# Value-weight PSUM banks and start-up order on PE and ACT, one extra Pool wait, and the order of slot turns in the last half iteration

A Trainium2 kernel in raw Bass, reviewed for correctness before it was run.

## The reference

~~~python
import numpy as np
import jax
import jax.numpy as jnp
def _softmax(x, axis=-1):
    return jax.nn.softmax(x, axis=axis)
def _gelu(x):
    return jax.nn.gelu(x, approximate=True)
def _silu(x):
    return jax.nn.silu(x)
def _sigmoid(x):
    return jax.nn.sigmoid(x)
def _layernorm(x, axis=-1, eps=1e-05):
    m = jnp.mean(x, axis=axis, keepdims=True)
    v = jnp.var(x, axis=axis, keepdims=True)
    return (x - m) / jnp.sqrt(v + eps)
def _scatter_add(tgt, idx, src, axis=0):
    return tgt.at[idx].add(src)
def _segment_sum(src, seg, n):
    return jax.ops.segment_sum(src, seg, n)
kernel_name = 'mk_flamingo_gated_d1_seqx_r4_d47246'
def setup_inputs(seed: int=0):
    np.random.seed(seed)
    _w = jnp.asarray
    def _rec_inputs():
        import jax
        import jax.numpy as jnp
        _rk = jax.random.key(seed)
        x = -9.806e-05 + 1 * jax.random.normal(jax.random.fold_in(_rk, 1), (4, 1024, 256), jnp.float32)
        _lenS = 1024 - jax.random.randint(jax.random.fold_in(_rk, 7), (4,), 0, max(1, 1024 // 4) + 1, jnp.int32)
        _lenS2 = 64 - jax.random.randint(jax.random.fold_in(_rk, 8), (4,), 0, max(1, 64 // 4) + 1, jnp.int32)
        _ctx_1024P = jax.random.normal(jax.random.fold_in(_rk, 11), (4, 16, 256), jnp.float32)
        _ctx_1024c = jax.random.dirichlet(jax.random.fold_in(_rk, 511), 0.3 * jnp.ones((16,), jnp.float32), (4, 64))
        _ctx_1024t = jnp.einsum('bsk,bkd->bsd', _ctx_1024c, _ctx_1024P)
        _ctx_1024t = _ctx_1024t * jax.lax.rsqrt(jnp.mean(jnp.square(_ctx_1024t)) + 1e-12) * 0.953939
        ctx_1024 = -1.52775e-05 + 0.999936 * (_ctx_1024t + 0.3 * jax.random.normal(jax.random.fold_in(_rk, 611), (4, 64, 256), jnp.float32))
        _g = jax.random.normal(jax.random.fold_in(_rk, 9001), (2, 1), jnp.float32)
        _g = jnp.sign(_g) * jnp.maximum(jnp.abs(_g), 1.0) + (_g == 0) * 1.0
        g_xattn = _g[0]
        g_ffn = _g[1]
        return (x, ctx_1024, g_xattn, g_ffn)
    x, ctx_1024, g_xattn, g_ffn = _rec_inputs()
    def _L0_xattn_setup():
        import jax, jax.numpy as jnp
        import numpy as np
        D = 256
        NUM_ITERS = 3
        EPS = 1e-06
        SCALE = D ** (-0.5)
        def rmsnorm(x, w, eps=EPS):
            return x * jax.lax.rsqrt(jnp.mean(x * x, axis=-1, keepdims=True) + eps) * w
        def gru_cell(x, h, wih, whh, bih, bhh):
            gx = x @ wih.T + bih
            gh = h @ whh.T + bhh
            xr, xz, xn = jnp.split(gx, 3, axis=-1)
            hr, hz, hn = jnp.split(gh, 3, axis=-1)
            r = jax.nn.sigmoid(xr + hr)
            z = jax.nn.sigmoid(xz + hz)
            n = jnp.tanh(xn + r * hn)
            return (1.0 - z) * n + z * h
        key = jax.random.key(seed)
        ks = jax.random.split(key, 8)
        B, K, M, d = (8, 64, 1024, D)
        w_std = d ** (-0.5)
        return {'slots': jax.random.normal(ks[0], (B, K, d), jnp.float32), 'P': jax.random.normal(ks[1], (B, M, d), jnp.float32), 'Wq': jax.random.normal(ks[2], (d, d), jnp.float32) * w_std, 'Wk': jax.random.normal(ks[3], (d, d), jnp.float32) * w_std, 'Wv': jax.random.normal(ks[4], (d, d), jnp.float32) * w_std, 'gru_wih': jax.random.normal(ks[5], (3 * d, d), jnp.float32) * w_std, 'gru_whh': jax.random.normal(ks[6], (3 * d, d), jnp.float32) * w_std, 'gru_bih': jnp.zeros((3 * d,), jnp.float32), 'gru_bhh': jnp.zeros((3 * d,), jnp.float32), 'slot_norm_w': jnp.ones((d,), jnp.float32), 'input_norm_w': jnp.ones((d,), jnp.float32)}
    _L0_xattn_all = _L0_xattn_setup()
    _L0_xattn_in = {k: v for k, v in _L0_xattn_all.items() if k in ('Wq', 'Wk', 'Wv', 'gru_wih', 'gru_whh', 'gru_bih', 'gru_bhh', 'slot_norm_w', 'input_norm_w')}
    del _L0_xattn_all
    def _L0_ffn_setup():
        import jax, jax.numpy as jnp
        import numpy as np
        import math
        E = 16
        TOP_K = 2
        D = 256
        F = 1024
        SH = 512
        key = jax.random.key(seed)
        ks = jax.random.split(key, 10)
        s = lambda k, shape, fan: jax.random.normal(k, shape, jnp.float32) / np.sqrt(fan)
        return {'x': jax.random.normal(ks[0], (32, 64, D), jnp.float32), 'gate_w': s(ks[1], (E, D), D), 'up_w': s(ks[2], (E, F, D), D), 'up_b': s(ks[3], (E, F), D), 'gw': s(ks[4], (E, F, D), D), 'gb': s(ks[5], (E, F), D), 'down_w': s(ks[6], (E, D, F), F), 'down_b': s(ks[7], (E, D), F), 'sh_gate_w': s(ks[8], (SH, D), D), 'sh_up_w': s(ks[9], (SH, D), D), 'sh_down_w': s(jax.random.fold_in(key, 11), (D, SH), SH)}
    _L0_ffn_all = _L0_ffn_setup()
    _L0_ffn_in = {k: v for k, v in _L0_ffn_all.items() if k in ('gate_w', 'up_w', 'up_b', 'gw', 'gb', 'down_w', 'down_b', 'sh_gate_w', 'sh_up_w', 'sh_down_w')}
    del _L0_ffn_all
    return {'x': x, 'ctx_1024': ctx_1024, 'g_xattn': g_xattn, 'g_ffn': g_ffn, 'L0_xattn_Wq': _L0_xattn_in['Wq'], 'L0_xattn_Wk': _L0_xattn_in['Wk'], 'L0_xattn_Wv': _L0_xattn_in['Wv'], 'L0_xattn_gru_wih': _L0_xattn_in['gru_wih'], 'L0_xattn_gru_whh': _L0_xattn_in['gru_whh'], 'L0_xattn_gru_bih': _L0_xattn_in['gru_bih'], 'L0_xattn_gru_bhh': _L0_xattn_in['gru_bhh'], 'L0_xattn_slot_norm_w': _L0_xattn_in['slot_norm_w'], 'L0_xattn_input_norm_w': _L0_xattn_in['input_norm_w'], 'L0_ffn_gate_w': _L0_ffn_in['gate_w'], 'L0_ffn_up_w': _L0_ffn_in['up_w'], 'L0_ffn_up_b': _L0_ffn_in['up_b'], 'L0_ffn_gw': _L0_ffn_in['gw'], 'L0_ffn_gb': _L0_ffn_in['gb'], 'L0_ffn_down_w': _L0_ffn_in['down_w'], 'L0_ffn_down_b': _L0_ffn_in['down_b'], 'L0_ffn_sh_gate_w': _L0_ffn_in['sh_gate_w'], 'L0_ffn_sh_up_w': _L0_ffn_in['sh_up_w'], 'L0_ffn_sh_down_w': _L0_ffn_in['sh_down_w']}
def reference(x, ctx_1024, g_xattn, g_ffn, L0_xattn_Wq, L0_xattn_Wk, L0_xattn_Wv, L0_xattn_gru_wih, L0_xattn_gru_whh, L0_xattn_gru_bih, L0_xattn_gru_bhh, L0_xattn_slot_norm_w, L0_xattn_input_norm_w, L0_ffn_gate_w, L0_ffn_up_w, L0_ffn_up_b, L0_ffn_gw, L0_ffn_gb, L0_ffn_down_w, L0_ffn_down_b, L0_ffn_sh_gate_w, L0_ffn_sh_up_w, L0_ffn_sh_down_w):
    import jax
    import jax.numpy as jnp
    def _L0_xattn_ref(slots, P, Wq, Wk, Wv, gru_wih, gru_whh, gru_bih, gru_bhh, slot_norm_w, input_norm_w):
        import jax, jax.numpy as jnp
        import numpy as np
        D = 256
        NUM_ITERS = 3
        EPS = 1e-06
        SCALE = D ** (-0.5)
        def rmsnorm(x, w, eps=EPS):
            return x * jax.lax.rsqrt(jnp.mean(x * x, axis=-1, keepdims=True) + eps) * w
        def gru_cell(x, h, wih, whh, bih, bhh):
            gx = x @ wih.T + bih
            gh = h @ whh.T + bhh
            xr, xz, xn = jnp.split(gx, 3, axis=-1)
            hr, hz, hn = jnp.split(gh, 3, axis=-1)
            r = jax.nn.sigmoid(xr + hr)
            z = jax.nn.sigmoid(xz + hz)
            n = jnp.tanh(xn + r * hn)
            return (1.0 - z) * n + z * h
        Pn = rmsnorm(P, input_norm_w)
        k_proj = Pn @ Wk.T
        v_proj = Pn @ Wv.T
        for _ in range(NUM_ITERS):
            sn = rmsnorm(slots, slot_norm_w)
            q_proj = sn @ Wq.T
            scores = jnp.einsum('bkd,bmd->bkm', q_proj, k_proj) * SCALE
            attn = jax.nn.softmax(scores, axis=-2)
            attn = attn / (jnp.sum(attn, axis=-1, keepdims=True) + EPS)
            updates = jnp.einsum('bkm,bmd->bkd', attn, v_proj)
            slots = gru_cell(updates, slots, gru_wih, gru_whh, gru_bih, gru_bhh)
        return slots
    def _L0_ffn_ref(x, gate_w, up_w, up_b, gw, gb, down_w, down_b, sh_gate_w, sh_up_w, sh_down_w):
        import jax, jax.numpy as jnp
        import numpy as np
        import math
        E = 16
        TOP_K = 2
        D = 256
        F = 1024
        SH = 512
        B, S, Dm = x.shape
        h = x.reshape(-1, Dm)
        T = h.shape[0]
        scores = jax.nn.sigmoid(h @ gate_w.T)
        cap = math.ceil(T / E * TOP_K)
        topk_score, topk_ids = jax.lax.top_k(scores.T, cap)
        xin = h[topk_ids]
        up = jnp.einsum('ecd,efd->ecf', xin, up_w) + up_b[:, None, :]
        g = jnp.einsum('ecd,efd->ecf', xin, gw) + gb[:, None, :]
        eo = jax.nn.silu(g) * up
        eo = jnp.einsum('ecf,edf->ecd', eo, down_w) + down_b[:, None, :]
        flat = (eo * topk_score[..., None]).reshape(-1, Dm)
        out = jnp.zeros_like(h).at[topk_ids.reshape(-1)].add(flat)
        out = out.reshape(B, S, Dm)
        shared = jax.nn.silu(jnp.einsum('bsd,fd->bsf', x, sh_gate_w)) * jnp.einsum('bsd,fd->bsf', x, sh_up_w)
        shared = jnp.einsum('bsf,df->bsd', shared, sh_down_w)
        return out + shared
    x = x + jnp.tanh(g_xattn[0]) * _L0_xattn_ref(_layernorm(x, axis=-1), ctx_1024, L0_xattn_Wq, L0_xattn_Wk, L0_xattn_Wv, L0_xattn_gru_wih, L0_xattn_gru_whh, L0_xattn_gru_bih, L0_xattn_gru_bhh, L0_xattn_slot_norm_w, L0_xattn_input_norm_w)
    x = x + jnp.tanh(g_ffn[0]) * _L0_ffn_ref(_layernorm(x, axis=-1), L0_ffn_gate_w, L0_ffn_up_w, L0_ffn_up_b, L0_ffn_gw, L0_ffn_gb, L0_ffn_down_w, L0_ffn_down_b, L0_ffn_sh_gate_w, L0_ffn_sh_up_w, L0_ffn_sh_down_w)
    return x
_drawn_inputs = setup_inputs
def setup_inputs(seed=0):
    import zlib
    import numpy as np
    out = dict(_drawn_inputs(seed))
    spreads = {'L0_xattn_gru_bih': (0.0, 0.1),
     'L0_xattn_gru_bhh': (0.0, 0.1),
     'L0_xattn_slot_norm_w': (1.0, 0.2),
     'L0_xattn_input_norm_w': (1.0, 0.2)}
    factors = {}
    for name, (base, spread) in spreads.items():
        noise = np.random.default_rng([zlib.crc32(name.encode()), seed]).standard_normal(out[name].shape)
        drawn = base * np.exp(spread * noise) if base else spread * noise
        out[name] = jnp.asarray(drawn.astype(out[name].dtype))
    for name, factor in factors.items():
        out[name] = (out[name] * factor).astype(out[name].dtype)
    return out
~~~

## The kernel before

This version passed the check below.

Parts that the change does not touch are left out, as marked.

~~~python
import concourse.bass as bass
from concourse import mybir
from contextlib import ExitStack
F32 = mybir.dt.float32
F32R = mybir.dt.float32r
F16 = mybir.dt.float16
I32 = mybir.dt.int32
U32 = mybir.dt.uint32
ALU = mybir.AluOpType
ACT = mybir.ActivationFunctionType
AX = mybir.AxisListType.X
P = 128
GROUP = 512
BLK = GROUP // P
RSQRT_MAGIC = 0x5F3759DF
class Steps:
    def __init__(self, eng, sem, done=0):
        self.eng, self.sem, self.n = eng, sem, done
    def add(self, ins):
        ins.then_inc(self.sem, 1)
        self.n += 1
    def wait(self):
# ... lines 23 to 33 left out
def flamingo_kernel(nc, x, ctx_tok, tanh_in, wq, wk_t, wv_t, wih_t, whh_t, vectors, gate_t,
                    w_expert, gate_b, up_b, down_b, w_shared, out):
    T, D = x.shape
    M = ctx_tok.shape[0]
    B = 4
    MB = M // B
    KC = D // P
    G = T // GROUP
    PAIRS = B // 2
    GPP = G // PAIRS
    ITERS = 3
    SCALE = float(D) ** -0.5
    RMS_EPS, LN_EPS, ATTN_EPS = 1e-6, 1e-5, 1e-6
    assert KC == 2 and MB == 64 and T // B == 2 * GROUP and GPP == 4
    NB = GPP * BLK
    LOW = 32
    NR = LOW + NB
    NT = GPP * BLK
    E = gate_t.shape[1]
    CAP = -(-T // E) * 2
    WCOL = 6 * P
    FS = w_shared.shape[1]
    FE = w_expert.shape[2]
    HALF_F = FE // 2
    LAG = 2
    BITS = 30
    EDGE = (BITS - LAG) // 2
    G_BIS = EDGE // BLK
    ROW = D + E
    BIG = 8192.0
    HALF_T = T // 2
    AW, BW = 32, 16
    NW = BLK * G
    HALVES = 2
    HW = NW // HALVES
    HC = HW * E
    RING = 4
    AHEAD = 5
    assert G * E == P and CAP == AW * BW and E % BLK == 0 and FS == BLK == 4
    with ExitStack() as whole:
        def ps(name, shape, dt=F32):
            return whole.enter_context(nc.psum_tensor(name, shape, dt))
        def sem(name):
            return whole.enter_context(nc.semaphore(name))
        START = 16512
# ... lines 79 to 95 left out
        O = 544
        END = O + 212288
# ... lines 98 to 232 left out
        HALF_S = T * 4
# ... lines 234 to 240 left out
        b_down = Region(O + 181248, O + 197632)("b_down", [P, E, D])
        side = ps("side", [P, 2, 512])
        ssq = side[:, 0, :]
        s_hi = sem("s_hi")
        s_lo = sem("s_lo")
# ... lines 246 to 248 left out
        def rows_of(b):
            return slice(b * MB, (b + 1) * MB)
        def sum_squares(pe, run, pair, g4, wait_read=None):
            pe.wait_ge(s_sq, run + 1)
            if wait_read is not None:
                pe.wait_ge(*wait_read)
# ... lines 255 to 266 left out
        W = 3 * D // 2
        FIRST = (0, 2, 1, 3)
        NORM_BY_VECTOR = (0, 2, 4, 5)
        NORM_BY_SCALAR = (1, 3, 6, 7)
        C_IDENT, C_KQ, C_MASK, C_PARTS = 3, 4, 14, 11
        C_OWN = C_MASK + 2 * GPP
        C_PICK = C_OWN + 4
# ... lines 274 to 282 left out
        m_w = sem("m_w")
        e_w = sem("e_w")
        a_whi = sem("a_whi")
        a_own = sem("a_own")
# ... lines 287 to 293 left out
        wide = ps("wide", [P, 4, 512])
        down = ps("down", [P, 2, 512])
        with ExitStack() as main:
            gate_banks = wide
            gate_r, gate_z, gate_h, gate_x = (gate_banks[:, i, :] for i in range(4))
            score = down
            rms_b = side[:, 1, :]
            csum_t = rms_b[:, P:P + NB]
            small = side[:, 0, :]
            logit = side[:, 1, :]
            egate, eup, edown, exps = wide[:, 0:2, :], wide[:, 2:4, :], down, side
            m_r, m_z, m_h, m_x = (sem(f"m_{n}") for n in "rzhx")
            a_r, a_z, a_h, a_n = (sem(f"a_{n}") for n in "rzhn")
            v_q = sem("v_q")
            v_pre, v_mix, v_new = (sem(f"v_{n}") for n in ("pre", "mix", "new"))
            v_ms = sem("v_ms")
            v_rms = sem("v_rms")
            v_rmsd = sem("v_rmsd")
            m_rmst = sem("m_rmst")
            v_diag = sem("v_diag")
            m_score, m_rms, m_csum = sem("m_score"), sem("m_rms"), sem("m_csum")
            a_rms = sem("a_rms")
            v_recd, m_rect, v_dia2, m_rec = (sem(n) for n in ("v_recd", "m_rect", "v_dia2", "m_rec"))
            v_mul, v_top, v_neg, a_exp, v_rden, v_rsum = (sem(n) for n in
                                                          ("v_mul", "v_top", "v_neg", "a_exp", "v_rden", "v_rsum"))
            v_rec, v_attn, a_attn, v_alo = sem("v_rec"), sem("v_attn"), sem("a_attn"), sem("v_alo")
            d_attn = [sem(f"d_attn{h}") for h in range(2)]
            d_first = sem("d_first")
            DMA_ATTN = 2 * 2 * 16
            v_sh1 = sem("v_sh1")
            n_x1 = sem("n_x1")
            a_pick = sem("a_pick")
            v_bias = sem("v_bias")
            POOL_LOW = ()
            small_banks = (side[:, 1, :], down[:, 0, :], down[:, 1, :], side[:, 0, :])
            vw_bank = (1, 2, 3, 0)
            def turn_banks(g):
                if g >= G1:
                    return down[:, :, :]
                first = FIRST.index(g) % 2 * KC
                return wide[:, first:first + KC, :]
            def normed(g):
                if g in NORM_BY_VECTOR:
                    return n_x, NORM_BY_VECTOR.index(g) + 1
                return n_x1, NORM_BY_SCALAR.index(g) + 1
            def norm_of(g):
                return (mv0, rstd0, shift0) if g < G1 else (mv1, rstd1, shift1)
            UNITS = 2 * G
            def tokens(pair, g4):
                g = pair * GPP + g4
                return slice(g * GROUP, (g + 1) * GROUP)
            LAST = ITERS - 1
            RUN_UNITS = ITERS * UNITS
            TURN = LAST * UNITS + 2 * GPP
            rows = nc.dram_tensor("token_rows", (T, ROW), F32, kind="Internal").ap()
            ids = nc.dram_tensor("token_ids", (E, CAP), U32, kind="Internal").ap()
            idv = ids.rearrange("(q f) (a b) -> a f q b", f=BLK, b=BW)
            hrows = rows[:, 0:D].rearrange("(g b p) d -> g p b d", b=BLK, p=P)
            orows = out.rearrange("(g b p) d -> g p b d", b=BLK, p=P)
            l_w = [sem("l_w0"), sem("l_w1")]
            l_idx, p_idx, g_in_, w_y = sem("l_idx"), sem("p_idx"), sem("gathered"), sem("w_y")
            hg = work[:, 0:4, :].rearrange("p a t -> p (a t)").rearrange("p (s b d) -> p s b d", b=BLK, d=D)
            x_ring = work[:, 4:8, :].rearrange("p a t -> p (a t)").rearrange("p (s b d) -> p s b d", b=BLK, d=D)
            above = work[:, 0, :]
            tie = work[:, 1, :]
            count = work[:, 2, :]
            taken = work[:, 3, :]
            slot = work[:, 4, :]
            ones = work[:, 5, :]
            slot_i = work[:, 6, :].bitcast(I32)
# ... lines 364 to 369 left out
            QS = E // BLK
            def digits(part, n):
                return part.bitcast(F16).rearrange("p (w q n e) -> p (w q) n e", q=QS, n=n, e=BLK)
            HOT_A, HOT_B = HC * AW // 2, HC * BW // 2
            HOT_K = HOT_A // KC
# ... lines 375 to 380 left out
            X_AGAIN = 32 + 32
# ... lines 382 to 384 left out
            v2 = sem("v2")
            v_x1, v_st, v_ln, a_norm, v_norm = (
                sem(n) for n in ("v_x1", "v_st", "v_ln", "a_norm", "v_norm"))
            a_hh, m_sub, a_hlo, v_hlo = sem("a_hh"), sem("m_sub"), sem("a_hlo"), sem("v_hlo")
            p_gw, p_sh, a_sh, p_neg, p_bit = (sem(n) for n in ("p_gw", "p_sh", "a_sh", "p_neg", "p_bit"))
# ... lines 390 to 411 left out
            def slot_banks(g):
                return (down, down, side, side, down, down, down, wide[:, 2:4, :])[g]
            def h_banks(g):
                return (side, side, side, side, side, down, wide[:, 0:2, :], down)[g]
            def h_low_done(g):
                return (a_hlo, g + 1) if g < G - 1 else (v_hlo, 1)
            CHAINS = ((0, 1, 2), (3, 4), (5,), (6,), (7,))
            CHAIN_OF = (0, 0, 0, 1, 1, 2, 3, 4)
# ... lines 420 to 429 left out
            def _(sp):
# ... lines 431 to 468 left out
                def load_x(g):
# ... lines 470 to 473 left out
                    else:
                        sp.wait_ge(v_x1, g - 1)
                    for k in range(KC):
                        sp.dma_start(x_part(g, k), xv[g][:, :, k * P:(k + 1) * P]).then_inc(l_x[g], 16)
                def store_x1(g):
                    sp.wait_ge(v_x1, g + 1)
                    for k in range(KC):
                        sp.dma_start(orows[g][:, :, k * P:(k + 1) * P],
# ... lines 482 to 555 left out
            def _(pool):
# ... lines 557 to 591 left out
                        n += 1
                assert n == C_PICK
                pool.wait_ge(n_x, 2)
                for b in range(B):
                    lo = (b % 2) * MB
                    pool.wait_ge(a_whi, 1 + b)
                    nc.gpsimd.tensor_tensor(kq_lo[:, :, b, lo:lo + MB], kq_f[:, :, b * MB:(b + 1) * MB],
                                            kq_hi[:, :, b, lo:lo + MB].bitcast(F32), ALU.subtract).then_inc(p_wlo, 1)
                pool.wait_ge(l_whh, 16)
                nc.gpsimd.tensor_copy(whh_hi[:, :, :], whh_sb[:, :, :]).then_inc(p_wlo, 1)
                pool.wait_ge(p_wlo, B + 1)
                nc.gpsimd.tensor_tensor(whh_lo[:, :, :], whh_sb[:, :, :], whh_hi[:, :, :].bitcast(F32),
                                        ALU.subtract).then_inc(p_wlo, 1)
                for pair in range(PAIRS):
                    pool.wait_ge(a_own, pair + 1)
                    if pair == 1:
                        pool.wait_ge(v_dia2, 1)
                    nc.gpsimd.tensor_tensor(vw_f[pair][:, :].bitcast(F32R), vw_f[pair][:, :],
                                            vw_own[pair][:, :].bitcast(F32), ALU.subtract).then_inc(p_own, 1)
                def low_of(g, run):
                    sl = slice(g * GROUP, (g + 1) * GROUP)
                    pool.wait_ge(s_hi, run + 1)
                    nc.gpsimd.tensor_tensor(slots_lo[:, :, sl], slots[:, :, sl], slots_hi[:, :, sl].bitcast(F32),
                                            ALU.subtract).then_inc(s_lo, 1)
                for g in POOL_LOW:
                    low_of(g, g)
                pool.wait_ge(s_lo, G)
                pool.sem_inc(s_sqk, G)
                pool.sem_inc(s_sq, G)
                for it in range(ITERS - 1):
                    for g in range(G):
                        run = it * G + g + G
                        pool.wait_ge(v_new, it * G + g + 2)
                        pool.wait_ge(s_ss, run - 1)
                        multiply(g)
                        pool.wait_ge(s_sqk, run + 1)
                        add_squares(pool, g)
                        low_of(g, run)
                def iota_select(dst, src, op, fill, base):
                    nc.gpsimd.affine_select(out=dst[:, :], in_=src[:, :], compare_op=op, fill=fill, base=base,
                                            pattern=[[1, P]], channel_multiplier=-1).then_inc(p2, 1)
                def shared_lo(f):
                    if f == 0:
                        pool.wait_ge(v_pre, LAST * UNITS + 2 * GPP + 3)
                    else:
                        pool.wait_ge(v_pre, LAST * UNITS + 2 * (GPP + f) + 2)
                    pool.wait_ge(t_tok, GPP + f)
                    pool.wait_ge(a_sh, f + 1)
                    nc.gpsimd.tensor_tensor(sh_lo[:, f, :], sh_full[:, f, :], sh_hi[:, f, :].bitcast(F32),
                                            ALU.subtract).then_inc(p_sh, 1)
                pool.wait_ge(m_x, TURN)
                pool.wait_ge(v_alo, 2 * PAIRS * ITERS)
                nc.gpsimd.memset(gw_hi[:, :, :].bitcast(F32), 0.0).then_inc(p2, 1)
                nc.gpsimd.memset(gw_lo[:, :, :].bitcast(F32), 0.0).then_inc(p2, 1)
                nc.gpsimd.memset(same_e[:, :], 0.0).then_inc(p2, 1)
                nc.gpsimd.memset(neg_f[:, :], 0.0).then_inc(p_neg, 1)
                for u in range(32):
                    nc.gpsimd.memset(bit_f[:, u:u + 1], float(1 << (29 - u)) if u < 30 else 0.0)
                    last = nc.gpsimd.memset(bit_i[:, u:u + 1], 1 << (28 - u) if u < 29 else 0)
                last.then_inc(p_bit, 1)
                pool.wait_ge(p_neg, 1)
                nc.gpsimd.affine_select(out=neg_f[:, :], in_=neg_f[:, :], compare_op=ALU.not_equal, fill=-1.0,
                                        base=0, pattern=[[-1, P]], channel_multiplier=1).then_inc(p_neg, 1)
                pool.wait_ge(p_neg, 2)
                nc.gpsimd.tensor_copy(neg_i[:, :], neg_f[:, :]).then_inc(p_neg, 1)
                pool.wait_ge(l_gw, 16)
                pool.wait_ge(p2, 2)
                nc.gpsimd.tensor_copy(gw_hi[:, :, P - E:P], gw_f[:, :, :]).then_inc(p_gw, 1)
                pool.wait_ge(p_gw, 1)
# ... lines 661 to 729 left out
            def _(pe):
                def gru_unit(it, pair, g4, c, between=None, parts=("first", "second", "attention"), early=None):
# ... lines 732 to 790 left out
                    pe.wait_ge(v_pre, u + 1)
                    from_attention(gate_x, 4 + c, True).then_inc(m_x, 1)
                def scores(s, pair, split, first=False, halves=range(2)):
                    if not first:
# ... lines 795 to 807 left out
                def turn_rms(s):
                    pe.wait_ge(v_rmsd, s + 1)
                    nc.tensor.transpose(rms_b[:, 0:P], rms_parts[:, :], ident[:, :]).then_inc(m_rmst, 1)
                def spread_rms(s, h):
                    if h == 0:
                        pe.wait_ge(v_diag, s + 1)
                    else:
                        pe.wait_ge(a_rms, 2 * s + 1)
                    if s == 0:
                        pe.wait_ge(a_pick, 1)
# ... lines 818 to 825 left out
                def turn_rec(s):
                    pe.wait_ge(v_recd, s + 1)
                    nc.tensor.transpose(rms_b[:, 0:P], rec_parts[:, :], ident[:, :]).then_inc(m_rect, 1)
                def spread_rec(s):
# ... lines 830 to 833 left out
                def half_iteration(it, pair, softmax, more):
# ... lines 835 to 839 left out
                    if softmax:
                        sum_squares(pe, first_run - 1, 1 - pair, GPP - 1, (v_ms, s))
                        scores(s, 1 - pair, (first_run - 1, first_run))
                        turn_rms(s)
                    gru_unit(it, pair, 1, 0, (lambda: spread_rms(s, 0)) if softmax else None)
                    if softmax:
                        spread_rms(s, 1)
                    gru_unit(it, pair, 1, 1)
                    if more:
                        sum_squares(pe, first_run, pair, 0, (v_ms, s + 1))
                    if turn:
                        turn_slots(0, (v_mul, 2 * s + 2))
                    gru_unit(it, pair, 2, 0, (lambda: column_sums(s)) if softmax else None)
                    def spread_after_slots():
                        if turn:
                            pe.wait_ge(v_x1, 1)
                        spread_rec(s)
                    gru_unit(it, pair, 2, 1, spread_after_slots if softmax else None,
# ... lines 858 to 860 left out
                    if turn:
                        turn_slots(1, (v_attn, 2 * s + 2))
                    gru_unit(it, pair, 3, 0)
                    gru_unit(it, pair, 3, 1, (lambda: turn_slots(2, (v_dia2, s + 1))) if turn else None)
                    if more:
                        sum_squares(pe, first_run + 2, pair, 2, (v_ms, s + 1))
# ... lines 867 to 880 left out
                def turn_block(g, k):
# ... lines 882 to 885 left out
                    return last
                def turn_slots(g, *free):
                    pe.wait_ge(v_new, LAST * G + g + 2)
                    for wait in free:
                        pe.wait_ge(*wait)
                    for k in range(KC):
                        last = turn_block(g, k)
                    last.then_inc(t_tok, 1)
                pe.wait_ge(c_pool, C_IDENT)
                pe.wait_ge(l_ctx, 16)
                for t in range(M // P):
                    for k in range(KC):
                        last = nc.tensor.transpose(small_banks[0][:, k * M + t * P:k * M + (t + 1) * P],
                                                   ctx_sb[:, t, k * P:(k + 1) * P], ident[:, :])
                last.then_inc(t_pn, 1)
                def project(bank, w, x_):
                    for j in range(KC):
                        for k in range(KC):
                            last = nc.tensor.matmul(bank[:, j * M:(j + 1) * M], w[:, k, j * P:(j + 1) * P],
                                                    x_[:, k, :], start=(k == 0), stop=(k == KC - 1))
                    last.then_inc(m_w, 1)
                def value_weights(n):
                    for k in range(KC):
                        last = nc.tensor.matmul(small_banks[vw_bank[n]][:, 0:W], vp_t[:, k, (n // 2) * P:(n // 2 + 1) * P],
                                                wih_sb[:, k, (n % 2) * W:(n % 2 + 1) * W],
                                                start=(k == 0), stop=(k == KC - 1))
                    last.then_inc(m_w, 1)
                pe.wait_ge(w_pn, 1)
                pe.wait_ge(l_wk, 16)
                project(small_banks[1], wk_sb, pn_t)
                pe.wait_ge(l_wv, 16)
                project(small_banks[2], wv_sb, pn_t)
                pe.wait_ge(e_w, 1)
                pe.wait_ge(l_wq, 16)
                project(small_banks[0], wq_sb, kp_t)
                turn_first(0)
                turn_first(2)
                pe.wait_ge(l_wih, 16)
                pe.wait_ge(e_w, 2)
                value_weights(0)
                value_weights(1)
                pe.wait_ge(e_w, 3)
                turn_rms(0)
                turn_first(1)
                turn_first(3)
                spread_rms(0, 0)
                value_weights(2)
                spread_rms(0, 1)
                pe.wait_ge(a_whi, B)
                pe.wait_ge(p_wlo, B)
                pe.wait_ge(e_w, 5)
                scores(0, 0, (2, 4), True, (0,))
                scores(0, 0, (2, 4), True, (1,))
                pe.wait_ge(a_rms, 2)
                value_weights(3)
                pe.sem_inc(s_ss, G)
                pe.wait_ge(p_wlo, B + 2)
                gru_unit(0, 0, 0, 0, None, ("first",))
                pe.wait_ge(e_w, 7)
                column_sums(0)
                turn_rec(0)
                spread_rec(0)
                gru_unit(0, 0, 0, 0, None, ("second", "attention"))
                gru_unit(0, 0, 0, 1, lambda: turn_first(4))
                turn_rms(1)
                turn_first(5)
                gru_unit(0, 0, 1, 0, lambda: turn_first(6))
                spread_rms(1, 0)
                turn_first(7)
                gru_unit(0, 0, 1, 1, lambda: spread_rms(1, 1))
                pe.wait_ge(s_s0, G)
                scores(1, 1, (G - 1, G))
                sum_squares(pe, G, 0, 0, (v_ms, 2))
                gru_unit(0, 0, 2, 0)
                gru_unit(0, 0, 2, 1)
                sum_squares(pe, G + 1, 0, 1, (v_ms, 2))
                gru_unit(0, 0, 3, 0, lambda: column_sums(1))
                gru_unit(0, 0, 3, 1, lambda: spread_rec(1), early=lambda: turn_rec(1))
                sum_squares(pe, G + 2, 0, 2, (v_ms, 2))
                half_iteration(0, 1, True, True)
                half_iteration(1, 0, True, True)
                half_iteration(1, 1, True, True)
                half_iteration(ITERS - 1, 0, True, False)
                def turn_h(g, *free):
                    if g < G - 1:
                        pe.wait_ge(a_norm, g + 1)
                    else:
                        pe.wait_ge(v_norm, 1)
                    for wait in free:
                        pe.wait_ge(*wait)
                    for b in range(BLK):
                        for k in range(KC):
                            last = nc.tensor.matmul(h_banks(g)[:, k, b * P:(b + 1) * P], hg[:, g % 2, b, k * P:(k + 1) * P],
                                                    ident[:, :], start=(b == 0), stop=(b == BLK - 1), is_transpose=True,
                                                    skip_group_check=True)
# ... lines 981 to 1006 left out
                def out_of_hidden(n, g, f):
                    pe.wait_ge(v_lo, n + 1)
                    if f == 0:
                        pe.wait_ge(a_y, g + 1)
                    for b in range(BLK):
                        tok = slice(b * P, (b + 1) * P)
                        for m, (h, w) in enumerate(((hid_hi, sh_hi), (hid_lo, sh_hi), (hid_hi, sh_lo))):
                            last = nc.tensor.matmul(down[:, b // 2, (b % 2) * D:(b % 2 + 1) * D], h[:, f, tok],
                                                    w[:, f, 4 * P:6 * P], start=(f == 0 and m == 0 and b % 2 == 0),
                                                    stop=(f == FS - 1 and m == 2), skip_group_check=True)
                    last.then_inc(m_dn, 1)
                def body(g, f, between=None):
                    n = g * FS + f
                    into_hidden(n + LAG, g + (f + LAG) // FS, (f + LAG) % FS, between)
                    out_of_hidden(n, g, f)
                def counting_body(g, f):
                    u = (g * FS + f) * 2 + LAG
                    body(g, f, lambda: count_product(u))
                    count_product(u + 1)
                def count_product(u):
                    pe.wait_ge(v_cnt, u + 1)
                    count_mm().then_inc(m_cnt, 1)
                pe.sem_inc(m_dn, FS)
                pe.sem_inc(k_dn, FE)
                def subtract_hi(g):
                    pe.wait_ge(a_hh, g + 1)
                    for k in range(KC):
                        last = nc.tensor.matmul(h_banks(g)[:, k, :], neg_i[:, :], slots_hi[:, k, group_of(g)],
                                                start=False, stop=True, skip_group_check=True)
                    last.then_inc(m_sub, 1)
                gru_unit(LAST, 1, 0, 0)
                gru_unit(LAST, 1, 0, 1, lambda: turn_slots(3, (v_x1, 3)))
                gru_unit(LAST, 1, 1, 0)
                turn_h(0, (v_x1, 4))
                pe.wait_ge(p_neg, 3)
                def turn_and_subtract():
                    turn_slots(4, (v_x1, 2))
                    subtract_hi(0)
                gru_unit(LAST, 1, 1, 1, turn_and_subtract)
                turn_h(1, (a_hlo, 1))
                gru_unit(LAST, 1, 2, 0, lambda: subtract_hi(1))
                turn_h(2, (a_hlo, 2))
                turn_slots(5, (v_x1, 5))
                gru_unit(LAST, 1, 2, 1, lambda: subtract_hi(2))
                turn_h(3, (a_hlo, 3))
                gru_unit(LAST, 1, 3, 0, lambda: subtract_hi(3))
                turn_slots(6, (v_x1, 6))
                turn_h(4, (a_hlo, 4))
                gru_unit(LAST, 1, 3, 1, lambda: subtract_hi(4))
                turn_h(5, (v_x1, 7))
                pe.wait_ge(p_gw, 2)
                pe.wait_ge(a_hlo, 5)
                router(0)
                turn_h(6, (a_r, RUN_UNITS + 1), (a_z, RUN_UNITS + 1))
                router(1)
                subtract_hi(5)
                pe.wait_ge(v_half, 1)
                pe.wait_ge(a_h, RUN_UNITS + 1)
                turn_block(G - 1, 0).then_inc(t_tok, 1)
                subtract_hi(6)
                pe.wait_ge(v_new, LAST * G + G + 1)
                pe.wait_ge(v_pre, RUN_UNITS + 1)
                turn_block(G - 1, 1).then_inc(t_tok, 1)
                for g in range(2, 7):
                    router(g)
                pe.wait_ge(p_sh, FS)
                turn_h(7, (a_hlo, 6))
                into_hidden(0, 0, 0)
                router(7).then_inc(m_log, 1)
                pe.wait_ge(p2, 3 + 2 * G + 6)
                into_hidden(1, 0, 1, lambda: count_product(0))
                for c in range(BLK):
                    last = nc.tensor.transpose(logit[:, c * P:(c + 1) * P], sg[:, c * P:(c + 1) * P], ident[:, :])
                last.then_inc(t_score, 1)
                count_product(1)
                with pe.Fori(0, G_BIS) as g:
                    for f in range(FS):
# ... lines 1084 to 1194 left out
                N = G * FS
# ... lines 1196 to 1216 left out
            def _(act):
# ... lines 1218 to 1237 left out
                def slots_high(it, pair, g4):
                    act.wait_ge(v_new, it * G + pair * GPP + g4 + 2)
                    sl = tokens(pair, g4)
                    nc.scalar.activation(slots_hi[:, :, sl], slots[:, :, sl], ACT.Copy).then_inc(s_hi, 1)
                def copy_rms(s, h, first=False):
                    act.wait_ge(m_rms, 2 * s + h + 1)
                    if not first:
                        act.wait_ge(d_attn[h], DMA_ATTN * s)
                    nc.scalar.activation(rms_c[:, h, :], rms_b[:, :], ACT.Copy).then_inc(a_rms, 1)
                def exponentials(s):
                    act.wait_ge(v_neg, s + 1)
                    nc.scalar.activation(expo[:, :], expo[:, :], ACT.Exp, bias=neg_top[:, :],
# ... lines 1250 to 1254 left out
                def half_iteration(it, pair, softmax, more=True):
# ... lines 1256 to 1266 left out
                    if softmax:
                        gru_unit(it, pair, 1, 0, lambda: copy_rms(s, 0), high(0), (lambda: copy_rms(s, 1),))
                        gru_unit(it, pair, 1, 1, None, (lambda: exponentials(s),))
                    else:
                        gru_unit(it, pair, 1, 0, None, high(0))
# ... lines 1272 to 1293 left out
                def first_high(g):
                    sl = slice(g * GROUP, (g + 1) * GROUP)
                    act.wait_ge(s_s0, FIRST.index(g) + 1)
                    nc.scalar.activation(slots_hi[:, :, sl], slots[:, :, sl], ACT.Copy).then_inc(s_hi, 1)
                def value_weights(n):
                    act.wait_ge(m_w, 4 + n)
                    nc.scalar.activation(vw_f[n // 2][:, (n % 2) * W:(n % 2 + 1) * W], small_banks[vw_bank[n]][:, 0:W],
                                         ACT.Copy, scale=ctx_rstd[:, n // 2:n // 2 + 1]).then_inc(e_w, 1)
                def own_weights(pair):
                    act.wait_ge(e_w, 5 + 2 * pair)
                    nc.scalar.activation(vw_own[pair][:, :], vw_f[pair][:, :], ACT.Copy).then_inc(a_own, 1)
                def new_high():
# ... lines 1306 to 1312 left out
                    nc.scalar.activation(ctx_sq[:, t, :], ctx_sb[:, t, :], ACT.Square,
                                         accum_out=csum[:, t:t + 1]).then_inc(c_act, 1)
                act.wait_ge(t_pn, 1)
                act.wait_ge(l_vec, 16)
                for k in range(KC):
                    last = nc.scalar.activation(pn_t[:, k, :], small_banks[0][:, k * M:(k + 1) * M], ACT.Copy,
                                                scale=vecs[:, 14 + k:15 + k])
                last.then_inc(w_pn, 1)
                act.wait_ge(m_w, 1)
                nc.scalar.activation(kp_t[:, :, :], small_banks[1], ACT.Copy).then_inc(e_w, 1)
                act.wait_ge(m_w, 2)
                nc.scalar.activation(vp_t[:, :, :], small_banks[2], ACT.Copy).then_inc(e_w, 1)
                act.wait_ge(c_pool, C_PICK)
                for r in (0, LOW):
                    last = nc.scalar.activation(pick_group[r:r + NB, :, :], pick_f[:, :, :], ACT.Copy)
                last.then_inc(a_pick, 1)
                normalise(1)
                act.wait_ge(m_w, 3)
                act.wait_ge(v_vec, 1)
                for k in range(KC):
                    last = nc.scalar.activation(kq_f[:, k, :], small_banks[0][:, k * M:(k + 1) * M], ACT.Copy,
                                                scale=scaled_w[:, k:k + 1])
                last.then_inc(e_w, 1)
                act.wait_ge(e_w, 3)
                act.wait_ge(c_pool, C_KQ)
                for b in range(B):
                    lo = (b % 2) * MB
                    nc.scalar.activation(kq_hi[:, :, b, lo:lo + MB], kq_f[:, :, b * MB:(b + 1) * MB],
                                         ACT.Copy).then_inc(a_whi, 1)
                normalise(3, range(0, 2))
                first_high(0)
                first_high(2)
                normalise(3, range(2, BLK))
                value_weights(0)
                value_weights(1)
                copy_rms(0, 0, True)
                first_high(1)
                first_high(3)
                copy_rms(0, 1, True)
                own_weights(0)
                value_weights(2)
                value_weights(3)
                exponentials(0)
                own_weights(1)
                act.wait_ge(l_g, 16)
                nc.scalar.activation(tanh_g[:, :], g_in[:, :], ACT.Tanh).then_inc(c_act, 1)
                attention_hi(0, 0)
                attention_hi(0, 1)
                act.wait_ge(v_alo, 1)
                for b in range(2):
                    act.dma_start(attn[rows_of(1 - b), 0, b, 0:GROUP].bitcast(F32), expo[rows_of(b), 0:GROUP])\
                        .then_inc(d_attn[0] if b else d_first, 16)
                act.wait_ge(v_bias, 1)
                gru_unit(0, 0, 0, 0, None, (), (lambda: normalise(6),))
                gru_unit(0, 0, 0, 1, None, (lambda: first_slots(5),), (lambda: normalise(7),))
                gru_unit(0, 0, 1, 0, lambda: first_slots(6), (lambda: copy_rms(1, 0), lambda: first_slots(7)))
                gru_unit(0, 0, 1, 1, None, (lambda: copy_rms(1, 1), new_high))
                gru_unit(0, 0, 2, 0, None, (lambda: slots_high(0, 0, 1),))
                gru_unit(0, 0, 2, 1, lambda: exponentials(1))
                gru_unit(0, 0, 3, 0, None, (lambda: slots_high(0, 0, 2),))
                gru_unit(0, 0, 3, 1, None, (lambda: attention_hi(1, 0), lambda: attention_hi(1, 1)))
                half_iteration(0, 1, True)
                half_iteration(1, 0, True)
                half_iteration(1, 1, True)
                half_iteration(ITERS - 1, 0, True, more=False)
                def shared_hi(f):
                    act.wait_ge(l_sh, 16)
                    nc.scalar.activation(sh_hi[:, f, :], sh_full[:, f, :], ACT.Copy).then_inc(a_sh, 1)
                def normalise_x1(g):
                    act.wait_ge(v_ln, CHAIN_OF[g] + 1)
                    if g >= 2:
                        act.wait_ge(w_rows[g % 2], 16 * (g // 2))
                        act.wait_ge(t_h, g - 1)
                    elif g == 0:
                        for moved in d_attn:
                            act.wait_ge(moved, DMA_ATTN * PAIRS * ITERS)
                    for b in range(BLK):
# ... lines 1390 to 1407 left out
                def scale_sums(g):
# ... lines 1409 to 1411 left out
                    nc.scalar.activation(y[:, :, :].rearrange("p b d -> p (b d)"),
                                         down[:, :, :].rearrange("p a c -> p (a c)"), ACT.Copy,
                                         scale=tanh_g[:, 1:2]).then_inc(a_y, 1)
                act.sem_inc(a_silu, 2)
# ... lines 1416 to 1500 left out
            def _(dve):
                def gru_group(it, pair, g4, first=(), second=()):
                    g = it * G + pair * GPP + g4
                    sl = tokens(pair, g4)
                    for c, between in enumerate((first, second)):
# ... lines 1506 to 1511 left out
                        dve.wait_ge(m_x, u + 1)
                        nc.vector.tensor_tensor(pre[:, :], pre[:, :], gate_x[:, :], ALU.add).then_inc(v_pre, 1)
                        for step in between:
                            step()
# ... lines 1516 to 1551 left out
                def scale_scores(s, h, first=False):
                    if not first:
                        dve.wait_ge(d_attn[h], DMA_ATTN * s)
                    dve.wait_ge(m_score, 2 * s + h + 1)
                    dve.wait_ge(a_rms, 2 * s + h + 1)
                    nc.vector.tensor_tensor(expo[:, h * GROUP:(h + 1) * GROUP], score[:, h, :], rms_c[:, h, :],
                                            ALU.mult).then_inc(v_mul, 1)
# ... lines 1559 to 1571 left out
                def csum_reciprocal(s):
# ... lines 1573 to 1576 left out
                    dve.wait_ge(v_rec, 3 * s + 2)
                    two_parts(rec_parts, rec, v_rec, 3 * (s + 1), v_recd)
                def spread_reciprocal(s):
                    dve.wait_ge(m_rect, s + 1)
# ... lines 1581 to 1598 left out
                def add_x(g, parts=range(KC)):
# ... lines 1600 to 1606 left out
                    if k == KC - 1:
                        last.then_inc(v_x1, 1)
                def statistics(g):
                    dve.wait_ge(v_x1, g + 1)
                    for t in range(g * BLK, (g + 1) * BLK):
                        nc.vector.bn_stats(stats2[:, t, :], slots[:, :, t * P:(t + 1) * P]).then_inc(v_st, 1)
# ... lines 1613 to 1772 left out
                def last_gates(g4, c, *between):
# ... lines 1774 to 1779 left out
                    dve.wait_ge(m_x, u + 1)
                    nc.vector.tensor_tensor(pre[:, :], pre[:, :], gate_x[:, :], ALU.add).then_inc(v_pre, 1)
                def mix_half(c, done):
                    u, m = LAST * UNITS + G * 2 - 2 + c, 2 * (ITERS * G - 1) + 2 * c
# ... lines 1784 to 1960 left out
                N = G * FS
# ... lines 1962 to 2051 left out
def _columns(v):
    import numpy as _np
    return _np.ascontiguousarray(_np.swapaxes(v.reshape(v.shape[:-1] + (-1, P)), -1, -2))
def _ffn_layout(gate, up, down):
    import numpy as _np
    f, d = gate.shape
    blocks, chunks = f // P, d // P
    into = [w.T.reshape(chunks, P, blocks, P)[k] for w in (gate, up) for k in range(chunks)]
    return _np.concatenate(into + [down.T.reshape(blocks, P, d).transpose(1, 0, 2)], axis=-1)
def kernel(x, ctx_1024, g_xattn, g_ffn, L0_xattn_Wq, L0_xattn_Wk, L0_xattn_Wv, L0_xattn_gru_wih, L0_xattn_gru_whh,
           L0_xattn_gru_bih, L0_xattn_gru_bhh, L0_xattn_slot_norm_w, L0_xattn_input_norm_w, L0_ffn_gate_w, L0_ffn_up_w,
# ... lines 2063 to 2092 left out
    for name, a in host.items():
        a = _np.ascontiguousarray(a)
        arrays[f"in_{name}"] = a
        args[name] = nc.dram_tensor(f"in_{name}", a.shape, mybir.dt.from_np(a.dtype), kind="ExternalInput").ap()
    out = nc.dram_tensor("out_tokens", host["x"].shape, F32, kind="ExternalOutput").ap()
# ... lines 2098 to 2101 left out
~~~

## The change

The start-up is rearranged so that the first scores, the softmax and the column sums wait behind fewer value-weight products. The second value product moves to `side[:, 0, :]`, the third reuses that bank, and the fourth goes to `gate_x`, which stays idle until the first attention gate. `exponentials(0)` moves ahead of the last two evacuations on ACT, and Pool holds back one squaring run until the second column-sum reciprocal is out. Near the end, `subtract_hi(0)` goes before `turn_slots(4)`, and `turn_slots(5)` before `turn_h(2)`, so that PE waits less.

~~~diff
--- before.py
+++ after.py
@@ -324,10 +324,10 @@
             n_x1 = sem("n_x1")
             a_pick = sem("a_pick")
             v_bias = sem("v_bias")
             POOL_LOW = ()
-            small_banks = (side[:, 1, :], down[:, 0, :], down[:, 1, :], side[:, 0, :])
-            vw_bank = (1, 2, 3, 0)
+            small_banks = (side[:, 1, :], down[:, 0, :], down[:, 1, :], side[:, 0, :], gate_x)
+            vw_bank = (1, 3, 3, 4)
             def turn_banks(g):
                 if g >= G1:
                     return down[:, :, :]
                 first = FIRST.index(g) % 2 * KC
@@ -622,8 +622,10 @@
                     for g in range(G):
                         run = it * G + g + G
                         pool.wait_ge(v_new, it * G + g + 2)
                         pool.wait_ge(s_ss, run - 1)
+                        if run == G + 2:
+                            pool.wait_ge(v_recd, 2)
                         multiply(g)
                         pool.wait_ge(s_sqk, run + 1)
                         add_squares(pool, g)
                         low_of(g, run)
@@ -922,28 +924,27 @@
                 turn_first(2)
                 pe.wait_ge(l_wih, 16)
                 pe.wait_ge(e_w, 2)
                 value_weights(0)
-                value_weights(1)
                 pe.wait_ge(e_w, 3)
                 turn_rms(0)
                 turn_first(1)
                 turn_first(3)
                 spread_rms(0, 0)
-                value_weights(2)
-                spread_rms(0, 1)
+                value_weights(1)
                 pe.wait_ge(a_whi, B)
                 pe.wait_ge(p_wlo, B)
-                pe.wait_ge(e_w, 5)
+                pe.wait_ge(e_w, 4)
                 scores(0, 0, (2, 4), True, (0,))
+                spread_rms(0, 1)
                 scores(0, 0, (2, 4), True, (1,))
-                pe.wait_ge(a_rms, 2)
-                value_weights(3)
                 pe.sem_inc(s_ss, G)
                 pe.wait_ge(p_wlo, B + 2)
                 gru_unit(0, 0, 0, 0, None, ("first",))
-                pe.wait_ge(e_w, 7)
+                pe.wait_ge(e_w, 5)
+                value_weights(2)
                 column_sums(0)
+                value_weights(3)
                 turn_rec(0)
                 spread_rec(0)
                 gru_unit(0, 0, 0, 0, None, ("second", "attention"))
                 gru_unit(0, 0, 0, 1, lambda: turn_first(4))
@@ -1039,15 +1040,15 @@
                 gru_unit(LAST, 1, 1, 0)
                 turn_h(0, (v_x1, 4))
                 pe.wait_ge(p_neg, 3)
                 def turn_and_subtract():
+                    subtract_hi(0)
                     turn_slots(4, (v_x1, 2))
-                    subtract_hi(0)
                 gru_unit(LAST, 1, 1, 1, turn_and_subtract)
                 turn_h(1, (a_hlo, 1))
                 gru_unit(LAST, 1, 2, 0, lambda: subtract_hi(1))
+                turn_slots(5, (v_x1, 5))
                 turn_h(2, (a_hlo, 2))
-                turn_slots(5, (v_x1, 5))
                 gru_unit(LAST, 1, 2, 1, lambda: subtract_hi(2))
                 turn_h(3, (a_hlo, 3))
                 gru_unit(LAST, 1, 3, 0, lambda: subtract_hi(3))
                 turn_slots(6, (v_x1, 6))
@@ -1343,17 +1344,17 @@
                 first_high(0)
                 first_high(2)
                 normalise(3, range(2, BLK))
                 value_weights(0)
-                value_weights(1)
-                copy_rms(0, 0, True)
                 first_high(1)
                 first_high(3)
+                copy_rms(0, 0, True)
                 copy_rms(0, 1, True)
+                value_weights(1)
                 own_weights(0)
+                exponentials(0)
                 value_weights(2)
                 value_weights(3)
-                exponentials(0)
                 own_weights(1)
                 act.wait_ge(l_g, 16)
                 nc.scalar.activation(tanh_g[:, :], g_in[:, :], ACT.Tanh).then_inc(c_act, 1)
                 attention_hi(0, 0)
~~~

## The check

The check is the build for the chip, then a run in the instruction-level simulator with its race detector on. The run must end, and the outputs must be finite and agree with the reference within bounds. The ways it can end:

A. it passes
B. a data race: two accesses to the same memory (SBUF, PSUM or DRAM) that nothing orders, a PSUM bank conflict among them
C. a semaphore race: a wait that different increments can meet, or an increment or clear that is not ordered with a wait and can change what the wait sees
D. deadlock or hang: instructions wait on each other for ever, whether the build finds the cycle, the simulator stops, or the run times out
E. NaN or inf turns up in an output or on the way
F. wrong values: finite, but they differ from the reference by more than the check allows
G. a read of memory that was never written or still holds another tile's data, or an access out of bounds
H. the build refuses the kernel: no space, an operand or instruction that the hardware rules do not allow, or a check of the builder such as low-precision accumulation
I. the chip stops the program with an error

## The review, before the run

**Counts.** `m_w` reaches 3 from the projections and 4 to 7 from value products 0 to 3, in the same order on PE. ACT still waits `m_w, 4 + n`. `e_w` is 1 to 3 for kp, vp and kq, then 4 to 7. `own_weights(0)` waits for 5 and `own_weights(1)` for 7; both counts are reached earlier in ACT's own order.

**down.** Product 0 writes `down[:, 0, :]` after `e_w, 2`. Score half 0 overwrites it after `e_w, 4`, which is exactly the evacuation of product 0. Half 1 uses `down[:, 1, :]`, last read for vp_t at `e_w` 2. The lowered wait is enough.

**side[:, 0, :].** Product 1 goes where product 2 stood before, after `spread_rms(0, 0)`, so the bank is equally free. Product 2 reuses it after `pe.wait_ge(e_w, 5)`. The next user is `sum_squares(pe, G, ...)`, much later. By then ACT has passed its own wait for `e_w` 7 and issued `attention_hi`, whose result PE needs first.

**side[:, 1, :].** The wait `a_rms, 2` is gone. `column_sums(0)` needs the exponentials, which need `v_neg`, hence both `scale_scores`, each waiting `a_rms, 2 * s + h + 1`. The order survives transitively. No value product uses this bank any more.

**gate_x.** This is the least obvious reuse.
- Before product 3, the bank held half of `turn_first(3)`. Score half 1 needs the highs and lows of groups 1 and 3, and `first_high(3)` waits `s_s0` 4, so the reads of that bank are complete.
- After product 3, the first gate write is `from_attention(gate_x, 4 + c, True)`. Its visible wait `v_pre, u + 1` appears to be met by an initial increment at u = 0, so it orders nothing here.
- The order comes from ACT: `own_weights(1)` waits `e_w` 7 before `attention_hi(0, 0)`, and PE cannot form an attention gate before that.
- A start matmul clears written-bits over its whole bank, as the PSUM page of the Trainium skill says. The open r and z sums are in other banks, and `gate_x` starts its own sum afterwards.

**Start-up cycles.**
- PE `spread_rms(0, 1)` waits for `copy_rms(0, 0)`, now behind `first_high(1)` and `first_high(3)`. Their turns are on PE before `spread_rms(0, 0)`. This would close a cycle only if DVE copied those groups after `scale_scores(0, 0)`. That DVE order is not shown, but it would be unnatural.
- `copy_rms(0, 1)` needs score half 0, which of `e_w` needs only 4, already behind ACT.
- `exponentials(0)` needs both score halves, all issued before PE waits for `e_w` 5, which is also behind ACT.
- Product 3 follows `column_sums(0)`, which needs the exponentials ACT has already issued.

**SBUF reuse.** `vp_t` and `wih_sb` are now read while DVE may run `csum_reciprocal(0)`. An overlay of these with rec or rec_parts would race. The parts appear to be prepared at start (`C_PARTS`), so an overlay is unlikely. Attention buffers are written after `own_weights(1)`.

**Pool.** At run G + 2 it waits for `v_recd` 2. PE takes the same condition in `turn_rec(1)` before it asks for `sum_squares(pe, G + 2, ...)`. The column sum for s = 1 is issued inside unit (0, 0, 3, 0) and uses no output of that Pool run. No cycle.

**Tail.**
- `subtract_hi(0)` writes side and `turn_slots(4)` writes down. `a_hh` 1 would have to depend on `v_x1` 5 to lock. `normalise_x1(3)`, the first ACT step that needs the second chain, waits `t_h` 2, and `turn_h(1)` already followed `a_hlo` 1. So ACT must do the first high before it.
- `turn_slots(5)` needs `v_x1` 5 and group 5's `v_new`, neither of which should need `turn_h(2)`. Its bank is down, that of `turn_h(2)` is side. Counts on `t_tok` and `t_h` keep their order.

**Numerics.** Same products, scales and dtypes; W = 384 fits one bank.

**Least trust:** the hidden DVE and ACT order around `first_high(3)` and the tail, then `gate_x`, where the protection is indirect.

Chances: A 86%, B 5%, C 1%, D 5%, E 0.5%, F 1%, G 0.5%, H 0.5%, I 0.5%.

Forecast: A

## The result

The version passed the check. It also gave the right result on a Trainium2 chip.

## An earlier try

An earlier version of this change failed with a data race:

~~~text
PsumBankConflict: PSUM bank conflict (core 0): PE WRITE(side) and the earlier Activation READ(side) both use PSUM bank 1, partitions 0-31, and nothing orders them: the earlier instruction is Activation instruction #16 and engine PE is only synchronized with Activation instructions through #8. Two engines may not access one 2048-byte PSUM bank within the same 32-partition quadrant at the same time, reads included and whether or not their bytes overlap (here partitions 0-127 on Activation and 0-127 on PE): the bank is one single-ported RAM per partition and the hardware does not arbitrate. On trn2 the NEFF runs to completion and NRT reports TRAINIUM_NC_ERROR_TYPE_PSUM_COLLISION (NRT_EXEC_COMPLETED_WITH_ERR, code 1004), a colliding read can return corrupted data and a colliding Activation or DVE write is mostly dropped; measured for every pairing of a PE write, an Activation read or write and a DVE read or write in one block, clean across quadrants and across banks. Order the two with a semaphore wait, or put them on different banks. (neuron-cc's scheduler fences such pairs, in a pass concourse does not run; Tile serializes the accesses to each PSUM bank.)
[cut]
~~~

From that version to this one:

~~~diff
--- before.py
+++ after.py
@@ -919,23 +919,23 @@
                 project(small_banks[2], wv_sb, pn_t)
                 pe.wait_ge(e_w, 1)
                 pe.wait_ge(l_wq, 16)
                 project(small_banks[0], wq_sb, kp_t)
                 turn_first(0)
                 turn_first(2)
                 pe.wait_ge(l_wih, 16)
                 pe.wait_ge(e_w, 2)
                 value_weights(0)
+                pe.wait_ge(e_w, 3)
                 turn_rms(0)
                 turn_first(1)
                 turn_first(3)
                 spread_rms(0, 0)
-                pe.wait_ge(e_w, 3)
                 value_weights(1)
                 pe.wait_ge(a_whi, B)
                 pe.wait_ge(p_wlo, B)
                 pe.wait_ge(e_w, 4)
                 scores(0, 0, (2, 4), True, (0,))
                 spread_rms(0, 1)
                 scores(0, 0, (2, 4), True, (1,))
                 pe.sem_inc(s_ss, G)
                 pe.wait_ge(p_wlo, B + 2)
~~~

## Which parts matter

Each of these was run through the same check:

- the change without its part at lines 626 to 626 (from `multiply(g)`) of the kernel before: passed the check
- the change without its part at lines 926 to 940 (from `value_weights(1)`) of the kernel before: failed with a data race ("PsumBankConflict: PSUM bank conflict (core 0): Activation READ(side) and the earlier PE WRITE(side) both use PSUM bank 0, partitions 0-31, and nothing orders them: the earlier instruction is PE instruction #93 and engine Activation is only synchronized with PE instructions through #81. Two engines may not access one 2048-byte PSUM bank within the same 32-partition quadrant at the same time, reads included and whether or not their bytes overlap (here partitions 0-127 on PE and 0-127 on Activation): the bank is one single-ported RAM per partition and the h")
- the change without its part at lines 944 to 946 (from `pe.wait_ge(e_w, 7)`) of the kernel before: deadlocked ("DeadlockException: Deadlock detected! / simulate(): machine quiescent with 23 timeline(s) still parked — deadlock: /   core 0 I-1021: parked on SemWait { wait: SyncWait { sync_type: semaphore, id: 130, ant_name: Some("e_w"), wait_mode: sem_ge_imm, wait_value: Some(7), wait_reg: None }, receive_overhead_ns: 12 }")

## Why

The change gives value products 1 and 3 other banks and moves products 1, 2 and 3 to later points in the PE stream. It holds because in each reused bank the new writer still comes after the last reader, by a direct wait or through other engines, and because PE and ACT were reordered together.

**side[:, 1, :].** The third projection goes to `small_banks[0]`, which is `side[:, 1, :]`. ACT reads it for `kq_f` and raises `e_w` to 3. `turn_rms(0)` then writes `rms_b`, the same bank. In this version `pe.wait_ge(e_w, 3)` stands before `turn_rms(0)`. The earlier try had it after `spread_rms(0, 0)` and failed: PE WRITE(side) against Activation READ(side), bank 1.

In that report PE was synchronized with ACT through #8 only, and the read was #16. This fits if #8 is the `vp_t` copy (`e_w` 2). After it come two pick copies, `normalise(1)` and two `kq_f` copies, which makes eight if `normalise` issues one instruction per block. Its body is left out, so this is an inference.

The old `pe.wait_ge(a_rms, 2)` could go. No value product uses this bank, and `column_sums(0)` should follow the exponentials, which depend on both `copy_rms` results through `scale_scores`.

**down[:, 0, :].** Product 0 sits here until ACT raises `e_w` to 4, and `scores` half 0 waits for exactly 4. A wait for 5 would close a cycle. PE would wait before `spread_rms(0, 1)`, while ACT is parked in `copy_rms(0, 1)` on `m_rms` 2, ahead of the `value_weights(1)` that raises `e_w` to 5. Not run.

**side[:, 0, :].** Products 1 and 2 share it. `pe.wait_ge(e_w, 5)` before `value_weights(2)` is the evacuation of product 1.

The run without the first PE part failed on bank 0. That variant issues products 2 and 3 twice. Its early product 2 already meets `m_w` 6, so ACT's `value_weights(2)` can read while PE, having waited only for `e_w` 5, writes product 2 again. This is the likeliest pair. The report does not name the calls, and the run does not isolate a single wait.

**Producers and waits.** Without the part at `pe.wait_ge(e_w, 7)`, products 2 and 3 are not issued at all. PE stands at the old wait for `e_w` 7. ACT stands at `m_w` 6 in `value_weights(2)`, and no PE instruction is left to raise it. The printed deadlock shows the `e_w` 7 wait. It is a missing producer, not a circular order.

**exponentials(0).** ACT issues it before `value_weights(2)`, and PE issues `column_sums(0)` between products 2 and 3. With the old ACT order, ACT would wait for `m_w` 7 before the exponentials. PE would wait for them in `column_sums(0)`, before the product that gives 7. Not run, and the body of `column_sums` is left out.

**gate_x.** Product 3 writes into one of the two banks that `turn_first(3)` used. The next gate write needs attention. On ACT, `attention_hi(0, 0)` follows `own_weights(1)`, which waits for `e_w` 7. The detector accepted this indirect order.

**Pool and tail.** The version without `pool.wait_ge(v_recd, 2)` passed, so this check does not need that wait. In the tail the swapped pairs use different banks: `side` for `h_banks(0)` and `h_banks(2)`, `down` for `slot_banks(4)` and `slot_banks(5)`.

**Not settled.** No run drops the bank table, the ACT order or the tail order alone. What the Pool wait is for is not shown.

## On a chip

The simulator's race detector judges order by semaphores, so it leaves open whether the chip's timing and PSUM behave as modelled; the PSUM page of the Trainium skill says the hardware does not arbitrate bank collisions and may return wrong data. Here the version also gave the right result on a Trainium2 chip, which is a stated result and no proof for every timing.

## The review in hindsight

The forecast of A was right. Two of the steps that support it stand out. One was "Score half 0 overwrites it after `e_w, 4`, which is exactly the evacuation of product 0". The other was the start-up trace, where `exponentials(0)` "needs both score halves, all issued before PE waits for `e_w` 5". Both compare a wait with the count its producer has reached at that point in its own stream.

There is one real gap. The paragraph on `side[:, 1, :]` discusses the removed `a_rms` wait and the value products. It does not say that `pe.wait_ge(e_w, 3)` before `turn_rms(0)` keeps that write off the `kq_f` read, and this is the place where the earlier try failed. `small_banks[0]`, `rms_b` and the third `e_w` increment in the printed code show the dependence. The review put its least trust elsewhere, in hidden DVE and ACT order and in `gate_x`.

The finding that the Pool wait makes no cycle was sound; the run without it shows that this check does not need it.

## What to carry to other kernels

When work moves within one engine's stream, list for each PSUM bank every alias that names it, and check that the wait on its last reader still stands before the first new writer. In the earlier try a wait that came only four calls later left a bank conflict. When a producer moves past a wait, recount that wait against what has been issued by then: the run that kept the old wait for `e_w` 7, with products 2 and 3 no longer issued, deadlocked.
